# A change to a kernel

A Trainium2 kernel in Tile. Each change is traced through the code before it is run; then its result is given, and at the end why.

## The inputs

The reference program's inputs, by name, type and shape:

~~~text
x: float32 [16, 256, 256]
ctx_1024: float32 [16, 256, 256]
mask_BxS2_bk1: bool [16, 256]
L0_attn_A: float32 [64, 64]
L0_attn_Bm: float32 [256, 64]
L0_attn_W_imp: float32 [256, 64]
L0_attn_W_router: float32 [64, 256]
L0_attn_compress: float32 [64, 256, 128]
L0_attn_K: float32 [8192, 128]
L0_attn_V: float32 [8192, 256]
L0_xattn_Wq: float32 [256, 1024]
L0_xattn_Wkv: float32 [256, 2048]
L0_xattn_Wo: float32 [1024, 256]
L0_xattn_bo: float32 [256]
L0_ffn_controller: float32 [256, 32, 4]
L0_ffn_f1: float32 [256, 32, 4, 32]
L0_ffn_bias: float32 [32, 4, 32]
L0_ffn_f2: float32 [32, 4, 32, 256]
~~~

## The kernel

This version passes the check below. Parts that the changes do not touch are left out, as marked.

~~~python
from contextlib import ExitStack
from functools import partial
import concourse.bass as bass
import concourse.tile as tile
from concourse import mybir
from concourse._compat import with_exitstack
F32 = mybir.dt.float32
FR = mybir.dt.float32r
BF = mybir.dt.bfloat16
U32 = mybir.dt.uint32
U8 = mybir.dt.uint8
AF = mybir.ActivationFunctionType
ALU = mybir.AluOpType
AX = mybir.AxisListType
PSUM = bass.MemoryType.PSUM
DRAM = bass.MemoryType.DRAM
B, S, D, T = 16, 256, 256, 4096
NT = T // 128
R, NC, NK, SD = 128, 64, 8192, 64
H, DH = 16, 64
E5 = 148.4131591025766
EM5 = 0.006737946999085467
@with_exitstack
def decoder(ctx, tc, x, xT, cT, mT, A, AT, Bm, WiT, WrT, comp, KT, V, Wq, Wkv, Wo, bo,
            ctl, f1, fb, f2, ident, tie, bd4, out):
    nc = tc.nc
    vec, act, pool, pe, sp = nc.vector, nc.scalar, nc.gpsimd, nc.tensor, nc.sync
    def mm3(ps, lh, ll, rh, rl, start, stop):
        pe.matmul(ps, lh, rh, start=start, stop=False)
        pe.matmul(ps, lh, rl, start=False, stop=False)
        return pe.matmul(ps, ll, rh, start=False, stop=stop)
    cst = ctx.enter_context(tc.tile_pool(name="cst", bufs=1))
    dr = ctx.enter_context(tc.tile_pool(name="dr", bufs=1, space=DRAM))
    idt = cst.tile([128, 128], F32, name="idt")
    sp.dma_start(idt, ident)
    mhalf = cst.tile([128, 1], F32, name="mhalf")
    pool.memset(mhalf, -0.5)
    scd = dr.tile([128, 4096], F32, name="scd")
    wks = dr.tile([128, 2, 2, 2048], F32, name="wks")
    x1d = [dr.tile([256, D], F32, name=f"x1d{b}") for b in range(B)]
    x1td = [dr.tile([128, 2, S], F32, name=f"x1td{b}") for b in range(B)]
    khd = [dr.tile([2, 64, H, S], F32, name=f"khd{p}") for p in range(B // 2)]
    kld = [dr.tile([2, 128, 8, S], F32, name=f"kld{p}") for p in range(B // 2)]
    vsd = [dr.tile([512, 1024], F32, name=f"vsd{p}") for p in range(B // 2)]
    x2d = [dr.tile([256, D], F32, name=f"x2d{b}") for b in range(B)]
    pmd = [dr.tile([128, 256], F32, name=f"pmd{b}") for b in range(B)]
    itd = dr.tile([128, 128, D], F32, name="itd")
    def ln_stats(y, sm):
        st = sm.tile([128, 6], F32, name="ln_st", tag="ln_st")
        vec.bn_stats(st, y)
        mv = sm.tile([128, 2], F32, name="ln_mv", tag="ln_mv")
        vec.bn_aggr(mv, st)
        rs = sm.tile([128, 1], F32, name="ln_rs", tag="ln_rs")
        pool.tensor_scalar(rs, mv[:, 1:2], 1e-5, None, ALU.add)
        pool.tensor_tensor(rs, rs, mhalf, ALU.pow)
        return mv, rs
    def ln_apply(dst, y, st):
        vec.tensor_scalar(dst, y, st[0][:, 0:1], st[1], ALU.subtract, ALU.mult)
    def layernorm(dst, y, sm):
        ln_apply(dst, y, ln_stats(y, sm))
    def split(hdst, ldst, f):
        act.copy(hdst, f)
        pool.tensor_tensor(ldst, f, hdst, ALU.subtract)
    sc = cst.tile([128, 2, 128], F32, name="sc")
    xb = cst.tile([128, 2, 256], F32, name="xb")
    def load_xb(b):
        sp.dma_start(xb, xT[:, b * 256:(b + 1) * 256].rearrange("(c p) s -> p c s", p=128))
    def load_sc(b, src):
        v = src.rearrange("(q c b) (k r) -> c b q k r", c=2, b=B, r=128)
        return [sp.dma_start(sc[:, dc, :], v[dc, b]) for dc in range(2)][1]
    def routing(KTh, KTl):
        with ExitStack() as es:
            ent = lambda **k: es.enter_context(tc.tile_pool(**k))
# ... lines 74 to 80 left out
            bank = lambda p, tag: p.tile([128, 512], F32, name=tag, tag=tag)
            Tk = p1.tile([128, 2, 2, 64], F32, name="sq")
# ... lines 83 to 87 left out
            bm = p1.tile([128, 2, 64], F32, name="bm")
            sp.dma_start(bm, Bm.rearrange("(c p) n -> p c n", p=128))
            wr = p1.tile([128, 2, 64], F32, name="wr")
            sp.dma_start(wr, WrT.rearrange("(c p) n -> p c n", p=128))
            xf = p1.tile([128, 8, 2, 512], F32, name="xf")
            xl = xf.rearrange("p g c t -> p (g c t)")
            for g in range(8):
                sp.dma_start(xf[:, g], xT[:, g * 512:(g + 1) * 512].rearrange("(c p) t -> p c t", p=128))
            wit = p1.tile([64, 256], F32, name="wit")
            sp.dma_start(wit, WiT)
            hpm = p1.tile([128, 2, 16, 32], F32, name="hpm")
            pool.memset(hpm, 0.0)
            w2 = p1.tile([128, 32], F32, name="w2")
            pool.memset(w2, 0.0)
            def load_comp(c, cf=None):
                if cf is None:
                    cf = cp.tile([128, 2048], F32, name="cf")
                sp.dma_start(cf, comp[:, c * 2048:(c + 1) * 2048])
                cfs.append(cf)
            cfs = []
            for c in range(5):
                load_comp(c)
            sq = [Tk]
            for k in range(7):
                t0 = sq[-1]
                ps = bank(ps_c, "chain")
                pe.matmul(ps[:, 0:128], t0[0:64, 1], t0[0:64, 0].rearrange("p a e -> p (a e)"), start=True, stop=True)
                pe.matmul(ps[:, 128:256], t0[0:64, 0], t0[0:64, 1].rearrange("p a e -> p (a e)"), start=True, stop=True)
                t1 = p1.tile([128, 2, 2, 64], F32, name=f"sq{k}")
# ... lines 117 to 119 left out
            for k in range(4):
                p, pp = sq[2 * k], sq[2 * k + 1]
                t = p1.tile([128, 2, 64], F32, name=f"sk{k}")
# ... lines 123 to 129 left out
            u = p1.tile([128, 2048], F32, name="u0")
# ... lines 131 to 137 left out
            hT = p1.tile([64, 16], F32, name="hT")
            last = {}
            u0 = u
            for k in range(4):
# ... lines 142 to 145 left out
                for hf in range(nh):
# ... lines 147 to 152 left out
                    if k < 3:
                        if hf == 0:
                            u = p1.tile([128, n], F32, name=f"u{k + 1}")
# ... lines 156 to 159 left out
            er = p1.tile([128, NT, 64], F32, name="er")
            mx = p1.tile([128, NT], F32, name="mx")
            def prefer(g, after):
# ... lines 163 to 168 left out
                rs = p1.tile([128, 512], F32, name="rs", bufs=2)
# ... lines 170 to 196 left out
            nm = p1.tile([128, 1], F32, name="nm")
            vec.tensor_reduce(nm, ips[:, 0:256], AX.X, ALU.max)
            vec.tensor_scalar(nm, nm, -1.0, None, ALU.mult)
            il = u1[:, 0:256]
            ss = p1.tile([128, 1], F32, name="ss")
# ... lines 202 to 205 left out
            load_xb(0)
            load_comp(6, xl[:, 4096:6144])
            load_comp(7, xl[:, 6144:8192])
            for c in range(8):
                kf = kp.tile([128, 1024], F32, name="kf", bufs=3)
                sl = slice(c * 1024, c * 1024 + 1024)
                sp.dma_start(kf, KT[:, sl])
                with tc.issue_after(ex.ins):
                    act.copy(KTh[:, sl], kf)
                pool.tensor_tensor(KTl[:, sl], kf, KTh[:, sl], ALU.subtract)
            vec.reciprocal(mx, mx)
            tps = bank(ps_a, "hps")
            for hf in range(2):
                pe.transpose(tps[:, hf * 128:(hf + 1) * 128], il[:, hf * 128:(hf + 1) * 128], idt)
            vec.tensor_tensor(hpm.rearrange("p h (j i) q -> p h j (i q)", j=4)[:, :, :, 0:100:33],
                              tps[:, 0:256].rearrange("p (h j i) -> p h j i", h=2, j=4)[:, :, :, 0:4],
                              mx.rearrange("p (j i h) -> p h j i", h=2, i=4), ALU.mult)
            nps = bank(ps_a, "vps")
            for i in range(4):
                for hf in range(2):
                    for j in range(4):
                        b = j * 4 + i
                        pe.matmul(nps[j * 32:(j + 1) * 32, 0:64], hpm[:, hf, b, :], er[:, b * 2 + hf, :],
                                  start=(i == 0 and hf == 0), stop=(i == 3 and hf == 1), tile_position=(0, j * 32))
            nw = p1.tile([128, 2, 64], F32, name="nw")
            rn = p1.tile([128, 1], F32, name="rn")
            vec.tensor_reduce(rn, nps[:, 0:64], AX.X, ALU.add)
            vec.scalar_tensor_tensor(rn, ss, 1e-8, rn, ALU.mult, ALU.add)
            vec.reciprocal(rn, rn)
            vec.tensor_scalar(nw, nps[:, 0:64].unsqueeze(1).broadcast_to([128, 2, 64]), rn, None, ALU.mult)
            wps = bank(ps_a, "hps")
            pe.transpose(wps[:, 0:128], nw.rearrange("p a n -> p (a n)"), idt)
            for g in range(2):
                r = slice(g * 64, g * 64 + 64)
                vec.tensor_copy(w2[r, g * 16:g * 16 + 16].rearrange("n (j i) -> n j i", i=4),
                                wps[r, 0:128].rearrange("n (j q) -> n j q", j=4)[:, :, 0:4])
            for c in range(8):
                so = xl[:, c * 512:(c + 1) * 512]
                ps = bank(ps_s, "scp")
                for q in range(4):
                    pe.matmul(ps[q * 32:(q + 1) * 32, :], w2, cfs[c][:, q * 512:(q + 1) * 512], start=True, stop=True,
                              tile_position=(0, q * 32))
                if c % 2:
                    act.copy(so, ps)
                else:
                    vec.tensor_copy(so, ps)
                if c in (3, 7):
                    if c == 7:
                        load_sc(0, xl[:, 0:4096])
                    sl = slice(c * 512 - 1536, c * 512 + 512)
                    sp.dma_start(scd[:, sl], xl[:, sl])
    def layer_a(wqh, wql):
        with ExitStack() as es:
            ent = lambda **k: es.enter_context(tc.tile_pool(**k))
            kp = ent(name="a_k", bufs=1, side="right")
            KTh = kp.tile([128, NK], FR, name="KTh")
            KTl = kp.tile([128, NK], FR, name="KTl")
            routing(KTh, KTl)
            ssp = [ent(name=f"a_s{k}", bufs=1) for k in range(2)]
            wp = ent(name="a_w", bufs=2)
            gp = ent(name="a_g", bufs=12)
            tp = ent(name="a_t", bufs=1)
            sm = ent(name="a_sm", bufs=6)
            psS = ent(name="psS", bufs=2, space=PSUM)
            psP = ent(name="psP", bufs=2, space=PSUM)
            psQ = ent(name="psQ", bufs=1, space=PSUM)
            psT = ent(name="psT", bufs=1, space=PSUM)
            def evac_split(ps):
                f = tp.tile([128, 512], F32, name="sf", bufs=4)
                t = tp.tile([128, 2, 512], FR, name="st", bufs=2)
                act.copy(f, ps)
                split(t[:, 0, :], t[:, 1, :], f)
                return t.bitcast(F32)
            cts = [None]
            vw_ = {}
            def wkv_unit(c):
                f = tp.tile([128, 512], F32, name="sf", bufs=4)
                t = tp.tile([128, 2, 512], FR, name="st", bufs=2)
                dc, o = c // 4, (c % 4) * 512
                with tc.issue_after(scl[1].ins):
                    sp.dma_start(f, Wkv[dc * 128:(dc + 1) * 128, o:o + 512])
                with tc.issue_after(ev[0].ins):
                    split(t[:, 0, :], t[:, 1, :], f)
                sp.dma_start(wks[:, :, dc, o:o + 512], t.bitcast(F32))
            def wq_unit(c):
                f = tp.tile([128, 512], F32, name="sf", bufs=4)
                dc, o = c // 2, (c % 2) * 512
                sp.dma_start(f, Wq[dc * 128:(dc + 1) * 128, o:o + 512])
                split(wqh[:, dc, o:o + 512], wql[:, dc, o:o + 512], f)
            def load_pair(p):
                cth = tp.tile([128, 2, 512], FR, name="cth")
                ctl_ = tp.tile([128, 2, 512], FR, name="ctl")
                for dc in range(2):
                    f = tp.tile([128, 512], F32, name="sf", bufs=4)
                    sp.dma_start(f, cT[dc * 128:(dc + 1) * 128, p * 512:(p + 1) * 512])
                    split(cth[:, dc, :], ctl_[:, dc, :], f)
                cts[0] = cth, ctl_
            def k_unit(p, c):
                cth, ctl_ = cts[0]
                w = wp.tile([128, 2, 2, 128], FR, name="kw")
                sp.dma_start(w.bitcast(F32), wks[:, :, :, c * 128:(c + 1) * 128])
                ps = psP.tile([128, 512], F32, name="pj")
                for dc in range(2):
                    mm3(ps, w[:, 0, dc, :], w[:, 1, dc, :], cth[:, dc, :], ctl_[:, dc, :], dc == 0, dc == 1)
                t = evac_split(ps).rearrange("q l (b s) -> q l b s", b=2)
                for hp in range(2):
                    sp.dma_start(khd[p][:, :, 2 * c + hp, :].rearrange("b d s -> d b s"), t[hp * 64:(hp + 1) * 64, 0])
                sp.dma_start(kld[p][:, :, c, :].rearrange("b q s -> q b s"), t[:, 1])
            def v_unit(p, c, tt):
                cth, ctl_ = cts[0]
                if tt == 0:
                    vw_[c] = wp.tile([128, 2, 2, 256], FR, name="vw")
                    sp.dma_start(vw_[c].bitcast(F32), wks[:, :, :, 1024 + c * 256:1280 + c * 256])
                w = vw_[c]
                ps = psP.tile([128, 512], F32, name="pj")
                for k in range(2):
                    tk = slice(tt * 256 + k * 128, tt * 256 + k * 128 + 128)
                    for dc in range(2):
                        mm3(ps[:, k * 256:(k + 1) * 256], cth[:, dc, tk], ctl_[:, dc, tk],
                            w[:, 0, dc, :], w[:, 1, dc, :], dc == 0, dc == 1)
                f = tp.tile([128, 512], F32, name="sf", bufs=4)
                act.copy(f, ps)
                sp.dma_start(vsd[p][tt * 256:(tt + 1) * 256, c * 256:(c + 1) * 256].rearrange("(k q) n -> q k n", q=128),
                             f.rearrange("q (k n) -> q k n", k=2))
            def make_q(b):
                if b:
                    load_xb(b)
                    scl[b] = load_sc(b, scd)
                ps = psQ.tile([128, 512], F32, name="pq")
                for dc in range(2):
                    pe.matmul(ps[:, 0:256], sc[:, dc, :], xb[:, dc, :], start=(dc == 0), stop=(dc == 1))
                qh = tp.tile([128, 256], FR, name="qh", bufs=2)
                ql = tp.tile([128, 256], FR, name="ql", bufs=2)
                qf = tp.tile([128, 256], F32, name="qf")
                act.copy(qf, ps[:, 0:256])
                split(qh, ql, qf)
                qs[b] = qh, ql
            sqr = 1.0 / (float(R) ** 0.5)
            qs, s_, g_, y_, scl, ev, sl_ = {}, {}, {}, {}, {}, {}, {}
            def score_chunk(n, c):
                qh, ql = qs[n // 2]
                tk = slice((n % 2) * 128, (n % 2) * 128 + 128)
                if c == 0:
                    s_[n] = ssp[n % 2].tile([128, NK], F32, name="s")
                ps = psS.tile([128, 1024], F32, name="ss")
                for k in range(2):
                    o = slice(c * 1024 + k * 512, c * 1024 + k * 512 + 512)
                    sl_[n, c] = mm3(ps[:, k * 512:(k + 1) * 512], qh[:, tk], ql[:, tk], KTh[:, o], KTl[:, o], True, True)
                ev[n] = act.copy(s_[n][:, c * 1024:(c + 1) * 1024], ps)
            def topk_max(n):
                s = s_[n]
                m8 = sm.tile([128, 8], F32, name="m8")
                vec.max(m8, s)
                w = sm.tile([128, 8], F32, name="w")
                nm = sm.tile([128, 1], F32, name="nm")
                act.mul(nm, m8[:, 0:1], -sqr)
                sw = sm.tile([128, 1], F32, name="sw")
                act.activation(w, m8, AF.Exp, bias=nm, scale=sqr, accum_out=sw)
                g_[n] = m8, w, sw
            def topk_index(n):
                m8, w, sw = g_[n]
                i8 = sm.tile([128, 8], U32, name="i8")
                vec.max_index(i8, m8, s_.pop(n))
                vec.reciprocal(sw, sw)
                act.activation(w, w, AF.Copy, scale=sw)
                gs = []
                for k in range(8):
                    g = gp.tile([128, D], F32, name="g")
                    pool.indirect_dma_start(out=g, out_offset=None, in_=V,
                                            in_offset=bass.IndirectOffsetOnAxis(ap=i8[:, k:k + 1], axis=0))
                    gs.append(g)
                g_[n] = gs, w
            def load_x(n):
                y_[n] = tp.tile([128, D], F32, name="y", bufs=3)
                sp.dma_start(y_[n], x[n * 128:n * 128 + 128, :])
            def combine(n):
                gs, w = g_.pop(n)
                y = y_[n]
                if n == N - 1:
                    for k in range(8):
                        vec.scalar_tensor_tensor(y, gs[k], w[:, k:k + 1], y, ALU.mult, ALU.add)
                else:
                    for k in range(8):
                        act.activation(gs[k], gs[k], AF.Copy, scale=w[:, k:k + 1])
                        if k:
                            pool.tensor_tensor(gs[0], gs[0], gs[k], ALU.add)
                    vec.tensor_tensor(y, y, gs[0], ALU.add)
                sq = tp.tile([128, D], F32, name="sq")
                st = sm.tile([128, 4], F32, name="lst")
                act.activation(sq, y, AF.Copy, scale=-1.0 / (16 * D), accum_out=st[:, 0:1])
                act.activation(sq, y, AF.Square, scale=1.0 / 16, bias=st[:, 0:1], accum_out=st[:, 1:2])
                pool.tensor_scalar(st[:, 1:2], st[:, 1:2], 1e-5, None, ALU.add)
                pool.tensor_tensor(st[:, 1:2], st[:, 1:2], mhalf, ALU.pow)
                pool.tensor_scalar(st[:, 2:3], st[:, 0:1], st[:, 1:2], 16.0, ALU.mult, ALU.mult)
                y_[n] = y, st
            def finish(n):
                b, tt = n // 2, n % 2
                tk = slice(tt * 128, tt * 128 + 128)
                y, st = y_.pop(n)
                act.activation(y, y, AF.Identity, scale=st[:, 1:2], bias=st[:, 2:3])
                sp.dma_start(x1d[b][tk, :], y)
                ps = psT.tile([128, 512], F32, name="pt")
                for dc in range(2):
                    pe.transpose(ps[:, dc * 128:(dc + 1) * 128], y[:, dc * 128:(dc + 1) * 128], idt)
                f = tp.tile([128, 2, 128], F32, name="x1f", bufs=2)
                act.copy(f, ps[:, 0:256].rearrange("p (c t) -> p c t", c=2))
                sp.dma_start(x1td[b][:, :, tk], f)
            make_q(0)
            for c in range(8):
                score_chunk(0, c)
            make_q(1)
            N = 2 * B
            for n in range(N + 2):
                fill = []
                if n < N:
                    topk_max(n)
                    if n == 0:
                        for c in range(8):
                            wkv_unit(c)
                    if 20 <= n < 24:
                        wq_unit(n - 20)
                    if n % 4 == 0:
                        load_pair(n // 4)
                    p, r = n // 4, n % 4
# ... lines 430 to 434 left out
                for c in range(8):
                    if n + 1 < N:
                        score_chunk(n + 1, c)
                    if fill and c in (1, 2, 3, 5, 7):
                        g = sl_.get((n + 1 - 0, c))
                        with tc.issue_after(g.ins) if g else ExitStack():
                            fill.pop(0)()
                    if c == 5:
                        if 0 <= n - 2 < N:
                            finish(n - 2)
                        if 0 <= n - 1 < N:
# ... lines 446 to 448 left out
                while fill:
                    fill.pop(0)()
                if 0 <= n - 1 < N:
                    combine(n - 1)
                if n % 2 == 1 and (n + 1) // 2 + 1 < B:
                    make_q((n + 1) // 2 + 1)
    def layer_b(wqh, wql):
        with ExitStack() as es:
            ent = lambda **k: es.enter_context(tc.tile_pool(**k))
            lp = ent(name="b_l", bufs=4, side="right")
            ep = ent(name="b_e", bufs=4, side="right")
            e1 = ent(name="b_e1", bufs=2)
            cb = ent(name="b_c", bufs=1)
            up = ent(name="b_u", bufs=3)
            cw = ent(name="b_cw", bufs=1)
            op = ent(name="b_o", bufs=2)
            sm = ent(name="b_sm", bufs=2)
            psE = ent(name="psE", bufs=4, space=PSUM)
            psA = ent(name="psA", bufs=2, space=PSUM)
            psQ = ent(name="psQ", bufs=1, space=PSUM)
            psO = ent(name="psO", bufs=1, space=PSUM)
            mu = cb.tile([128, 2, 16], U8, name="mu")
            sp.dma_start(mu, mT.rearrange("(c p) b -> p c b", p=128))
            ub = cb.tile([128, 2, 16], F32, name="ub")
            vec.tensor_copy(ub, mu)
            vec.tensor_scalar(ub, ub, E5 - EM5, EM5, ALU.mult, ALU.add)
            vts = []
            for k in range(2):
                vts.append(cb.tile([128, 2, 512], F32, name=f"v{k}"))
            on = cb.tile([128, 32], F32, name="on")
            pool.memset(on, 1.0)
            qk, uz_, o_, x1_, z_, x1T, es_ = {}, {}, {}, {}, {}, {}, {}
            def load_batch(b):
                xh = e1.tile([128, 2, 256], FR, name="x1Th")
                xl = e1.tile([128, 2, 256], FR, name="x1Tl")
                xf = e1.tile([128, 2, 256], F32, name="x1Tf", bufs=1)
                sp.dma_start(xf, x1td[b])
                split(xh, xl, xf)
                x1T[b] = xh, xl
            def load_x1(b):
                x1 = op.tile([128, 2, D], F32, name="x1", bufs=3)
                sp.dma_start(x1, x1d[b].rearrange("(c p) d -> p c d", p=128))
                pool.tensor_tensor(x1, x1, bob.unsqueeze(1).broadcast_to([128, 2, D]), ALU.add)
                x1_[b] = x1
            def load_quarter(i):
                b, g = i // 4, i % 4
                p, k = b // 2, b % 2
                if g == 0:
                    load_batch(b)
                hs = slice(g * 4, g * 4 + 4)
                k1 = lp.tile([128, 4, 256], FR, name="k1")
                k2 = lp.tile([128, 2, 256], FR, name="k2")
                for hf in range(2):
                    sp.dma_start(k1.bitcast(F32)[hf * 64:(hf + 1) * 64], khd[p][k, :, hs, :])
                sp.dma_start(k2.bitcast(F32), kld[p][k, :, g * 2:g * 2 + 2, :])
                q1 = lp.tile([128, 2, 2, 256], FR, name="q1")
                xh, xl = x1T[b]
                ps = psQ.tile([128, 512], F32, name="pq")
                for c in range(2):
                    w = slice((2 * g + c) * 128, (2 * g + c) * 128 + 128)
                    for dc in range(2):
                        mm3(ps[:, c * 256:(c + 1) * 256], wqh[:, dc, w], wql[:, dc, w], xh[:, dc, :], xl[:, dc, :], dc == 0, dc == 1)
                pv = ps.rearrange("p (c s) -> p c s", c=2)
                rows = slice(0, 64), slice(64, 128)
                for hp in range(2):
                    act.copy(q1[rows[hp], hp], pv[rows[hp]])
                for hp in range(2):
                    vec.tensor_tensor(q1[rows[1 - hp], hp], pv[rows[hp]], q1[rows[hp], hp], ALU.subtract)
                qk[i] = q1, k1, k2
            def load_v(m):
                b, g = m // 2, m % 2
                p, o = b // 2, (b % 2) * 256
                sp.dma_start(vts[m % 2], vsd[p][o:o + 256, g * 512:(g + 1) * 512].rearrange("(c j) n -> j c n", j=128))
            def scores(m, pr):
                b = m // 2
                q1, k1, k2 = qk[2 * m + pr // 2]
                pq = pr % 2
                e = ep.tile([128, 1024], F32, name="e")
                pss = [psE.tile([128, 2, 256], F32, name=f"sps{a}", bufs=2) for a in range(2)]
                for jc in range(2):
                    j = slice(jc * 128, jc * 128 + 128)
                    for hp in range(2):
                        pe.matmul(pss[hp][:, jc, :], k1[:, pq * 2 + hp, j], q1[:, hp, pq, :], start=True, stop=False)
                    for hp in range(2):
                        hs = slice(hp * 64, hp * 64 + 64)
                        pe.matmul(pss[hp][:, jc, :], k2[hs, pq, j], q1[hs, hp, pq, :], start=False, stop=True)
                for hp in range(2):
                    act.activation(e.rearrange("p (c a s) -> p a c s", c=2, a=2)[:, hp], pss[hp], AF.Exp, scale=DH ** -0.5)
                for jc in range(2):
                    w = e[:, jc * 512:(jc + 1) * 512]
                    vec.tensor_scalar(w, w, ub[:, jc, b:b + 1], EM5, ALU.min, ALU.max)
                es = ep.tile([128, 512], F32, name="es")
                pool.tensor_tensor(es, e[:, 0:512], e[:, 512:1024], ALU.add)
                return e, es
            def weigh(m, pr, e, es):
                v = vts[m % 2]
                if pr == 0:
                    uz_[m] = up.tile([128, 4, 512], F32, name="uz")
                av = psA.tile([128, 512], F32, name="av")
                for jc in range(2):
                    for hp in range(2):
                        h = pr * 2 + hp
                        pe.matmul(av[hp * 64:(hp + 1) * 64, 0:256], v[:, jc, h * 64:(h + 1) * 64],
                                  e[:, jc * 512 + hp * 256:jc * 512 + hp * 256 + 256], start=(jc == 0), stop=(jc == 1))
                if pr % 2 == 0:
                    es_[m] = es
                    act.copy(uz_[m][:, pr, 0:256], av[:, 0:256])
                else:
                    for q in range(4):
                        pe.matmul(av[q * 32:(q + 1) * 32, 256:512], on, (es_[m], es)[q // 2][:, (q % 2) * 256:(q % 2) * 256 + 256],
                                  start=True, stop=True, tile_position=(0, q * 32))
                    act.copy(uz_[m][:, pr, 0:256], av[:, 0:256])
                    vec.reciprocal(uz_[m][:, pr, 256:512], av[:, 256:512])
                if pr == 3:
                    z_[m] = op.tile([128, 4, 256], F32, name="rz", bufs=2)
                    for q in range(4):
                        for k in range(2):
                            r = q % 2 * 64 + k * 32
                            sp.dma_start(z_[m][r:r + 32, q // 2::2, :], uz_[m][q * 32:q * 32 + 32, 1::2, 256:512])
            def norm(m):
                oh = op.tile([128, 4, 256], FR, name="oh", bufs=3)
                ol = op.tile([128, 4, 256], FR, name="ol", bufs=3)
                of = op.tile([128, 4, 256], F32, name="of", bufs=1)
                vec.tensor_tensor(of, uz_.pop(m)[:, :, 0:256], z_.pop(m), ALU.mult)
                split(oh, ol, of)
                o_[m] = oh, ol
            tl_ = {}
            def tail(b, qt):
                x1 = x1_[b]
                halves = [o_[2 * b], o_[2 * b + 1]]
                if qt == 0:
                    tl_[b] = [op.tile([128, 2, 256], FR, name="x2Th", bufs=1), op.tile([128, 2, 256], FR, name="x2Tl", bufs=1)], []
                ts_ = slice(qt * 128, qt * 128 + 128)
                ps = psO.tile([128, 512], F32, name="po")
                for c in range(8):
                    oh, ol = halves[c // 4]
                    mm3(ps[:, 0:256], oh[:, c % 4, ts_], ol[:, c % 4, ts_], woh[:, c, :], wol[:, c, :], c == 0, c == 7)
                y = op.tile([128, D], F32, name="y")
                vec.tensor_tensor(y, ps[:, 0:256], x1[:, qt, :], ALU.add)
                layernorm(y, y, sm)
                tl_[b][1].append(y)
            def tail_t(b, qt):
                x2T, ys = tl_[b]
                y = ys[qt]
                ts_ = slice(qt * 128, qt * 128 + 128)
                sp.dma_start(x2d[b][ts_, :], y)
                pt = psO.tile([128, 512], F32, name="po")
                for dc in range(2):
                    pe.transpose(pt[:, dc * 128:(dc + 1) * 128], y[:, dc * 128:(dc + 1) * 128], idt)
                ptv = pt[:, 0:256].rearrange("p (c t) -> p c t", c=2)
                act.copy(x2T[0][:, :, ts_], ptv)
                vec.tensor_tensor(x2T[1][:, :, ts_], ptv, x2T[0][:, :, ts_], ALU.subtract)
            def tail_r(b):
                x2T, _ = tl_.pop(b)
                ps = psO.tile([128, 512], F32, name="po")
                for dc in range(2):
                    mm3(ps[:, 0:256], cth[:, dc, :], ctl_[:, dc, :], x2T[0][:, dc, :], x2T[1][:, dc, :], dc == 0, dc == 1)
                lg = op.tile([128, 8, 32], F32, name="lg", bufs=1)
                vec.tensor_tensor(lg, ps[:, 0:256].rearrange("p (g t) -> p g t", t=32),
                                  tieb.unsqueeze(1).broadcast_to([128, 8, 32]), ALU.add)
                gm = sm.tile([128, 8], F32, name="gm")
                vec.tensor_reduce(gm, lg, AX.X, ALU.max)
                vec.tensor_tensor(lg, lg, gm.unsqueeze(2).broadcast_to([128, 8, 32]), ALU.is_equal)
                sp.dma_start(pmd[b], lg.rearrange("p g t -> p (g t)"))
            M = 2 * B
            pend = []
            jobs = {}
            for m in range(M):
                jobs.setdefault(4 * m + 10, []).append(partial(norm, m))
            for b in range(B):
                for k, f in enumerate((partial(tail, b, 0), partial(tail, b, 1), partial(tail_t, b, 0), partial(tail_t, b, 1),
                                       partial(tail_r, b))):
                    jobs.setdefault(8 * b + 15 + k, []).append(f)
            for i in range(2):
                load_quarter(i)
            load_v(0)
            for i in range(4 * M + 20):
                m, pr = i // 4, i % 4
                if i == 3:
                    cth = cw.tile([128, 2, 128], FR, name="cth")
                    ctl_ = cw.tile([128, 2, 128], FR, name="ctl")
                    f = e1.tile([128, 1024], F32, name="e")
                    fv = f[:, 0:256].rearrange("p (c n) -> p c n", c=2)
                    sp.dma_start(fv, ctl.rearrange("(c p) n -> p c n", p=128))
                    act.copy(cth, fv)
                    vec.tensor_tensor(ctl_, fv, cth, ALU.subtract)
                    bob = cw.tile([128, D], F32, name="bob")
                    sp.dma_start(bob, bo.rearrange("(a d) -> a d", a=1).broadcast_to([128, D]))
                    tieb = cw.tile([128, 32], F32, name="tieb")
                    sp.dma_start(tieb, tie.rearrange("(a d) -> a d", a=1).broadcast_to([128, 32]))
                    woh = cw.tile([128, 8, 256], FR, name="woh")
                    wol = cw.tile([128, 8, 256], FR, name="wol")
                    for c in range(2):
                        f = e1.tile([128, 1024], F32, name="e")
# ... lines 643 to 658 left out
    def layer_f():
        with ExitStack() as es:
            ent = lambda **k: es.enter_context(tc.tile_pool(**k))
# ... lines 662 to 670 left out
            m4 = wa.tile([128, 4], F32, name="m4", bufs=1)
            sp.dma_start(m4, bd4)
            fbt = wa.tile([128, 32], F32, name="fbt", bufs=1)
            sp.dma_start(fbt, fb)
            pm_, x2_, xs_, dsp_, dd_, w_, y_ = {}, {}, {}, {}, {}, {}, {}
            def load_x2(b):
                x2_[b] = wa.tile([128, 2, D], F32, name="x2")
                sp.dma_start(x2_[b], x2d[b].rearrange("(c p) d -> p c d", p=128))
            def disp(h, ehs, i):
# ... lines 680 to 682 left out
                if i == 0:
                    for eh in ehs:
                        dsp_[h, eh] = dps[eh].tile([128, 2, 64, 64], F32, name="dsp")
                if c == 0:
                    if b not in pm_:
                        pm_[b] = pp.tile([128, 256], F32, name=f"pm{b}")
                        sp.dma_start(pm_[b], pmd[b])
                    load_x2(b)
                xs = wa.tile([128, 2, D], FR, name="xs")
# ... lines 692 to 694 left out
                pt = psT.tile([128, 512], F32, name="pt")
                pe.transpose(pt[:, 0:n], pm_[b][er, tk], idt[er, er])
                bdt = wa.tile([128, 4, 128], FR, name="bdt", bufs=2)
# ... lines 698 to 700 left out
                if len(ehs) == 1:
                    ps = psX.tile([128, 2, 256], F32, name="px")
                    pss = [ps[:, dc] for dc in range(2)]
                else:
                    pss = [psX.tile([128, 512], F32, name="px") for dc in range(2)]
# ... lines 706 to 725 left out
            def load_w(h, k2):
                f1t = wk.tile([128, 2, 256], F32, name="f1t")
                sp.dma_start(f1t, f1[:, k2 * 256:(k2 + 1) * 256].rearrange("(c p) n -> p c n", p=128))
                f2t = wk.tile([128, 2, D], F32, name="f2t")
                sp.dma_start(f2t, f2[k2 * 256:(k2 + 1) * 256, :].rearrange("(c p) n -> p c n", p=128))
                w_[h, k2] = f1t, f2t
            def ffn(h, k2):
                eh = k2 // 8
                dsp = dsp_[h, eh]
                if k2 == 0:
                    dd_[h] = dd.tile([128, 64, D], F32, name="dd")
                f1t, f2t = w_.pop((h, k2))
                ps = psI.tile([128, 2, 64], F32, name="pi", padded_shape=[128, 2, 256])
# ... lines 739 to 745 left out
                inn = wk.tile([128, 2, 64], F32, name="inn", bufs=2)
                bd = wk.tile([128, 2, 2, 4, 32], F32, name="bd", bufs=2)
# ... lines 748 to 751 left out
                it = wk.tile([128, 2, 2, D], F32, name="it", bufs=3)
                for c in range(2):
                    pq = psX.tile([128, 512], F32, name="px")
# ... lines 755 to 764 left out
            def combine(h, j):
                b = h * 8 + j
                load_x2(b)
                y = wk.tile([128, 2, D], F32, name="y", bufs=3)
                ps = psT.tile([128, 512], F32, name="pt")
# ... lines 770 to 775 left out
                mv = sm.tile([128, 2, 2], F32, name="f_mv")
                for c in range(2):
                    st = sm.tile([128, 6], F32, name="f_st")
                    vec.bn_stats(st, y[:, c])
                    vec.bn_aggr(mv[:, c], st)
                rs = sm.tile([128, 2, 2], F32, name="f_rs")
# ... lines 782 to 786 left out
            def store(h, j):
                b = h * 8 + j
                y, rs = y_.pop(b)
                for c in range(2):
                    act.activation(y[:, c], y[:, c], AF.Identity, scale=rs[:, c, 0:1], bias=rs[:, c, 1:2])
                sp.dma_start(out[b * 256:(b + 1) * 256, :].rearrange("(c p) d -> p c d", p=128), y)
            def comb(h, f=None):
                for j in range(9):
                    if j < 8:
                        combine(h, j)
                    if j:
                        store(h, j - 1)
                    if f:
                        f(j)
            ws = [(h, k) for h in range(2) for k in range(16)]
            nw = 0
            def run(h, k):
                nonlocal nw
                while nw < min(len(ws), h * 16 + k + 4):
                    load_w(*ws[nw])
                    nw += 1
                ffn(h, k)
# ... lines 809 to 823 left out
    with tc.tile_pool(name="wq", bufs=1, side="right") as qp:
        wqh = qp.tile([128, 2, 1024], FR, name="wqh")
        wql = qp.tile([128, 2, 1024], FR, name="wql")
# ... lines 827 to 829 left out
def kernel(x, ctx_1024, mask_BxS2_bk1, L0_attn_A, L0_attn_Bm, L0_attn_W_imp, L0_attn_W_router, L0_attn_compress,
# ... lines 831 to 864 left out
    for name, v in host.items():
        v = np.ascontiguousarray(v)
        arrays[f"in_{name}_dram"] = v
        args.append(nc.dram_tensor(f"in_{name}_dram", v.shape, mybir.dt.from_np(v.dtype), kind="ExternalInput").ap())
    args.append(nc.dram_tensor("out_0_dram", (T, D), F32, kind="ExternalOutput").ap())
# ... lines 870 to 874 left out
~~~

## The check

Each version is built for the chip and then run in the instruction-level simulator with its race detector on. The run must end, and the outputs must be finite and agree with the reference within bounds. A version can fail by a data race, a semaphore race, a deadlock, NaN or inf, wrong values, a read of memory that it has not written, or a refusal by the build. The simulator fills memory that was never written with NaN and refuses most reads of bytes that still belong to an earlier tile. Tile gives a tile its slot at its first write; tiles of one tag take their slots in the order in which the code first writes them, while other ready work may be reordered; a deadlock over slots is found when the kernel is built.

## Change 1, to the kernel above

~~~diff
--- before.py
+++ after.py
@@ -18,6 +18,7 @@
 NT = T // 128
 R, NC, NK, SD = 128, 64, 8192, 64
 H, DH = 16, 64
+NQ = 6
 E5 = 148.4131591025766
 EM5 = 0.006737946999085467
 @with_exitstack
@@ -44,7 +45,8 @@
     vsd = [dr.tile([512, 1024], F32, name=f"vsd{p}") for p in range(B // 2)]
     x2d = [dr.tile([256, D], F32, name=f"x2d{b}") for b in range(B)]
     pmd = [dr.tile([128, 256], F32, name=f"pmd{b}") for b in range(B)]
-    itd = dr.tile([128, 128, D], F32, name="itd")
+    qd = [dr.tile([4, 128, 512], F32, name=f"qd{b}") for b in range(NQ)]
+    zd = [dr.tile([8, 256], F32, name=f"zd{m}") for m in range(2 * B)]
     def ln_stats(y, sm):
         st = sm.tile([128, 6], F32, name="ln_st", tag="ln_st")
         vec.bn_stats(st, y)
@@ -263,7 +265,7 @@
             routing(KTh, KTl)
             ssp = [ent(name=f"a_s{k}", bufs=1) for k in range(2)]
             wp = ent(name="a_w", bufs=2)
-            gp = ent(name="a_g", bufs=12)
+            gp = ent(name="a_g", bufs=10)
             tp = ent(name="a_t", bufs=1)
             sm = ent(name="a_sm", bufs=6)
             psS = ent(name="psS", bufs=2, space=PSUM)
@@ -341,7 +343,7 @@
                 split(qh, ql, qf)
                 qs[b] = qh, ql
             sqr = 1.0 / (float(R) ** 0.5)
-            qs, s_, g_, y_, scl, ev, sl_ = {}, {}, {}, {}, {}, {}, {}
+            qs, s_, g_, y_, scl, ev, sl_, x1T = {}, {}, {}, {}, {}, {}, {}, {}
             def score_chunk(n, c):
                 qh, ql = qs[n // 2]
                 tk = slice((n % 2) * 128, (n % 2) * 128 + 128)
@@ -390,7 +392,7 @@
                         if k:
                             pool.tensor_tensor(gs[0], gs[0], gs[k], ALU.add)
                     vec.tensor_tensor(y, y, gs[0], ALU.add)
-                sq = tp.tile([128, D], F32, name="sq")
+                sq = gs[1]
                 st = sm.tile([128, 4], F32, name="lst")
                 act.activation(sq, y, AF.Copy, scale=-1.0 / (16 * D), accum_out=st[:, 0:1])
                 act.activation(sq, y, AF.Square, scale=1.0 / 16, bias=st[:, 0:1], accum_out=st[:, 1:2])
@@ -407,14 +409,31 @@
                 ps = psT.tile([128, 512], F32, name="pt")
                 for dc in range(2):
                     pe.transpose(ps[:, dc * 128:(dc + 1) * 128], y[:, dc * 128:(dc + 1) * 128], idt)
-                f = tp.tile([128, 2, 128], F32, name="x1f", bufs=2)
+                f = tp.tile([128, 2, 128], F32, name="x1f", bufs=1)
                 act.copy(f, ps[:, 0:256].rearrange("p (c t) -> p c t", c=2))
-                sp.dma_start(x1td[b][:, :, tk], f)
+                if b < NQ:
+                    if tt == 0:
+                        x1T[b] = [tp.tile([128, 2, 2, 128], FR, name=f"x1T{l}", bufs=1) for l in range(2)]
+                    split(x1T[b][0][:, tt], x1T[b][1][:, tt], f)
+                else:
+                    sp.dma_start(x1td[b][:, :, tk], f)
+            def q_unit(b, g):
+                xh, xl = x1T[b]
+                ps = psP.tile([128, 512], F32, name="pj")
+                for c in range(2):
+                    w = slice((2 * g + c) * 128, (2 * g + c) * 128 + 128)
+                    for dc in range(2):
+                        mm3(ps[:, c * 256:(c + 1) * 256], wqh[:, dc, w], wql[:, dc, w], xh[:, :, dc, :], xl[:, :, dc, :], dc == 0, dc == 1)
+                f = tp.tile([128, 512], F32, name="sf", bufs=4)
+                act.copy(f, ps)
+                sp.dma_start(qd[b][g], f)
             make_q(0)
             for c in range(8):
                 score_chunk(0, c)
             make_q(1)
             N = 2 * B
+            nq = [0]
+            qpos = lambda n: ((4,) if 5 <= n < N and nq[0] < 4 * NQ else ())
             for n in range(N + 2):
                 fill = []
                 if n < N:
@@ -422,8 +441,8 @@
                     if n == 0:
                         for c in range(8):
                             wkv_unit(c)
-                    if 20 <= n < 24:
-                        wq_unit(n - 20)
+                    if 1 <= n < 5:
+                        wq_unit(n - 1)
                     if n % 4 == 0:
                         load_pair(n // 4)
                     p, r = n // 4, n % 4
@@ -439,6 +458,10 @@
                         g = sl_.get((n + 1 - 0, c))
                         with tc.issue_after(g.ins) if g else ExitStack():
                             fill.pop(0)()
+                    if c in qpos(n):
+                        with tc.issue_after(sl_[n + 1, c].ins) if n + 1 < N else ExitStack():
+                            q_unit(*divmod(nq[0], 4))
+                        nq[0] += 1
                     if c == 5:
                         if 0 <= n - 2 < N:
                             finish(n - 2)
@@ -475,8 +498,10 @@
             vts = []
             for k in range(2):
                 vts.append(cb.tile([128, 2, 512], F32, name=f"v{k}"))
-            on = cb.tile([128, 32], F32, name="on")
-            pool.memset(on, 1.0)
+            on = cb.tile([128, 2, 32], F32, name="on")
+            pool.memset(on, 0.0)
+            for r in range(2):
+                pool.memset(on[:, r, r * 16:r * 16 + 16], 1.0)
             qk, uz_, o_, x1_, z_, x1T, es_ = {}, {}, {}, {}, {}, {}, {}
             def load_batch(b):
                 xh = e1.tile([128, 2, 256], FR, name="x1Th")
@@ -493,7 +518,7 @@
             def load_quarter(i):
                 b, g = i // 4, i % 4
                 p, k = b // 2, b % 2
-                if g == 0:
+                if g == 0 and b >= NQ:
                     load_batch(b)
                 hs = slice(g * 4, g * 4 + 4)
                 k1 = lp.tile([128, 4, 256], FR, name="k1")
@@ -502,12 +527,16 @@
                     sp.dma_start(k1.bitcast(F32)[hf * 64:(hf + 1) * 64], khd[p][k, :, hs, :])
                 sp.dma_start(k2.bitcast(F32), kld[p][k, :, g * 2:g * 2 + 2, :])
                 q1 = lp.tile([128, 2, 2, 256], FR, name="q1")
-                xh, xl = x1T[b]
-                ps = psQ.tile([128, 512], F32, name="pq")
-                for c in range(2):
-                    w = slice((2 * g + c) * 128, (2 * g + c) * 128 + 128)
-                    for dc in range(2):
-                        mm3(ps[:, c * 256:(c + 1) * 256], wqh[:, dc, w], wql[:, dc, w], xh[:, dc, :], xl[:, dc, :], dc == 0, dc == 1)
+                if b < NQ:
+                    ps = lp.tile([128, 512], F32, name="qf", bufs=3)
+                    sp.dma_start(ps, qd[b][g])
+                else:
+                    xh, xl = x1T[b]
+                    ps = psQ.tile([128, 512], F32, name="pq")
+                    for c in range(2):
+                        w = slice((2 * g + c) * 128, (2 * g + c) * 128 + 128)
+                        for dc in range(2):
+                            mm3(ps[:, c * 256:(c + 1) * 256], wqh[:, dc, w], wql[:, dc, w], xh[:, dc, :], xl[:, dc, :], dc == 0, dc == 1)
                 pv = ps.rearrange("p (c s) -> p c s", c=2)
                 rows = slice(0, 64), slice(64, 128)
                 for hp in range(2):
@@ -537,39 +566,42 @@
                 for jc in range(2):
                     w = e[:, jc * 512:(jc + 1) * 512]
                     vec.tensor_scalar(w, w, ub[:, jc, b:b + 1], EM5, ALU.min, ALU.max)
-                es = ep.tile([128, 512], F32, name="es")
+                es = ep.tile([128, 512], F32, name="es", bufs=7)
                 pool.tensor_tensor(es, e[:, 0:512], e[:, 512:1024], ALU.add)
                 return e, es
             def weigh(m, pr, e, es):
                 v = vts[m % 2]
                 if pr == 0:
-                    uz_[m] = up.tile([128, 4, 512], F32, name="uz")
+                    uz_[m] = up.tile([128, 4, 256], F32, name="uz")
+                    es_[m] = []
+                es_[m].append(es)
                 av = psA.tile([128, 512], F32, name="av")
                 for jc in range(2):
                     for hp in range(2):
                         h = pr * 2 + hp
                         pe.matmul(av[hp * 64:(hp + 1) * 64, 0:256], v[:, jc, h * 64:(h + 1) * 64],
                                   e[:, jc * 512 + hp * 256:jc * 512 + hp * 256 + 256], start=(jc == 0), stop=(jc == 1))
-                if pr % 2 == 0:
-                    es_[m] = es
-                    act.copy(uz_[m][:, pr, 0:256], av[:, 0:256])
-                else:
-                    for q in range(4):
-                        pe.matmul(av[q * 32:(q + 1) * 32, 256:512], on, (es_[m], es)[q // 2][:, (q % 2) * 256:(q % 2) * 256 + 256],
-                                  start=True, stop=True, tile_position=(0, q * 32))
-                    act.copy(uz_[m][:, pr, 0:256], av[:, 0:256])
-                    vec.reciprocal(uz_[m][:, pr, 256:512], av[:, 256:512])
                 if pr == 3:
+                    for r in range(2):
+                        for q in range(4):
+                            pe.matmul(av[q * 32:(q + 1) * 32, 256:512], on[:, r, :],
+                                      es_[m][q % 2 * 2 + r][:, (q // 2) * 256:(q // 2) * 256 + 256],
+                                      start=(r == 0), stop=(r == 1), tile_position=(0, q * 32))
+                act.copy(uz_[m][:, pr, :], av[:, 0:256])
+                if pr == 3:
+                    es_.pop(m)
+                    zr = up.tile([128, 256], F32, name="zr", bufs=2)
+                    vec.reciprocal(zr, av[:, 256:512])
+                    sp.dma_start(zd[m], zr[0:128:16, :])
                     z_[m] = op.tile([128, 4, 256], F32, name="rz", bufs=2)
-                    for q in range(4):
-                        for k in range(2):
-                            r = q % 2 * 64 + k * 32
-                            sp.dma_start(z_[m][r:r + 32, q // 2::2, :], uz_[m][q * 32:q * 32 + 32, 1::2, 256:512])
+                    for hp in range(2):
+                        sp.dma_start(z_[m][hp * 64:hp * 64 + 64].rearrange("p a s -> p (a s)"),
+                                     zd[m][hp * 4:hp * 4 + 4, :].rearrange("(o a) s -> o (a s)", o=1).broadcast_to([64, 1024]))
             def norm(m):
                 oh = op.tile([128, 4, 256], FR, name="oh", bufs=3)
                 ol = op.tile([128, 4, 256], FR, name="ol", bufs=3)
                 of = op.tile([128, 4, 256], F32, name="of", bufs=1)
-                vec.tensor_tensor(of, uz_.pop(m)[:, :, 0:256], z_.pop(m), ALU.mult)
+                vec.tensor_tensor(of, uz_.pop(m), z_.pop(m), ALU.mult)
                 split(oh, ol, of)
                 o_[m] = oh, ol
             tl_ = {}
~~~

### Trace

1. The diff, in order.
 - `NQ = 6` is new. DRAM `itd` goes; `qd[b]` [4,128,512] and `zd[m]` [8,256] come.
 - `gp` goes from 12 to 10 slots. `sq` becomes `gs[1]`.
 - `x1f` goes from 2 slots to 1. For b < 6, `finish` splits into `x1T0` and `x1T1`, FR [128,2,2,128], `bufs=1`.
 - `q_unit(b, g)` reads them through tags `pj` and `sf` and writes `qd[b][g]`. `qpos` places one at c == 4 of each n from 5.
 - `wq_unit` moves from n = 20..23 to n = 1..4.
 - Layer B: `on` becomes [128,2,32]; `load_quarter` loads `qf` from `qd` when b < 6.
 - `es` gets 7 slots. `uz` shrinks to 256 columns, and `zr`, `zd` and broadcast loads into `rz` replace the eight copies.

2. Was `itd` read anywhere? Its printed occurrence is only the declaration. Most of lines 739 to 764 are left out, and the `it` tile there is in SBUF; nothing printed reads `itd`.

3. Space in layer A, per partition. `g` gives back 2 x 1 KiB, `sq` 1 KiB and `x1f` 1 KiB. The two `x1T` tags take 2 x 2 KiB. The net growth is 0 bytes. Layer B: `qf` +6 KiB, `es` +6 KiB, `zr` +2 KiB, `uz` -12 KiB, `on` +128 bytes. The net is about 2.1 KiB; the total cannot be formed from the printed lines.

4. Is `sq = gs[1]` clean? `pool.tensor_tensor(gs[0], gs[0], gs[1], ALU.add)` reads it before. The tile framework orders the ACT write after that read, and after the VectorE read in the N-1 branch. The output is scratch and has D columns. Closed.

5. Are `wqh` and `wql` written before `q_unit`? `wq_unit(0..3)` runs at n = 1..4, while the first `q_unit` is at n = 5. Each writes 512 of 1024 columns for dc = c // 2, so all four quarters are covered. Closed.

6. Shapes in `q_unit`: `x1T[b][0][:, tt]` is [128,2,128], equal to `f`. `xh[:, :, dc, :]` is [128, 2 (tt), 128], 256 moving columns in token order, into `ps[:, c*256:(c+1)*256]`. That is one bank. The two column groups are finished in sequence, so clearing the written-bits by the second start leaves complete data of the first. `qd[b][g]` holds what `ps` held before. Closed.

7. The new denominator. At pr == 3, quadrant q reads `es_[m][q%2*2 + r]`, half q // 2, and the `on[:, r]` columns place r at rows r*16..r*16+15. `zr[0:128:16]` has rows 2q+r, that is, (hp = q//2, pr = 2*(q%2)+r). `zd[m][hp*4 : hp*4+4]` is thus pr 0..3 of hp, which matches `rz` [64 rows, 4, 256]. Start at r = 0 clears the written-bits of each quadrant, whose columns 0:256 are already complete. All 32 rows get a nonzero sum over the two passes: rows 0-15 from r = 0 and rows 16-31 from r = 1. The reciprocal is finite. Closed. `es` holds four per m with 7 slots, released at pr == 3; the next m needs two more in flight before that, so this order has room.

8. Who frees the single `x1T` slot? A new `x1T[b]` is first written by `finish(2b)`, at n = 2b+2. Its readers are units 4b..4b+3. One unit is issued per n, so unit u falls at n = 5+u and batch b is read at n = 5+4b..8+4b.
 - b = 0: written at n = 2, 3; read at n = 5..8.
 - b = 1: first written at n = 4, before any reader of b = 0 in code order. The slot frees only after unit 3 at n = 8.
 - b = 5: first written at n = 12; needs unit 19, at n = 24.
 The question is whether later work can run ahead far enough each time.

9. Early trip, b = 1. The split of `finish(2)` waits and holds `x1f` (one slot). `finish(3)` has transposed into `pt` (one slot), and its copy waits for `x1f`. `finish(4)`, 5 and 6 cannot transpose, so they hold the three `y` slots. y7 cannot be loaded, so `combine(7)` waits and keeps its 8 `g` tiles. Unit 3 needs, by `issue_after(sl_[n + 1, c].ins)`, score chunk (9, 4), hence `s_[7]` released by `max_index(7)`. That depends on `m8` and an `i8` slot only, both available. Unit 3 can be scheduled, so no cycle here.

10. Middle trip, b = 3. `finish(6)` waits for unit 11 at n = 16, after chunk (17, 4), which needs `max_index(15)`. Held are y8..y10, with y11 stopped. The `g` tiles are 8 of n = 11 and 2 of n = 12, so `i8` of 12..15 are in use, four of six. Still possible.

11. Last trip, b = 5. `finish(10)`'s split waits for `x1T[4]`, read by units 16..19 at n = 21..24.
 - `x1f` is held by 10 and `pt` by 11; y12, y13 and y14 fill `y`. y15 has no slot.
 - `combine(15)` waits, so `g` holds 8 tiles of n = 15 and 2 of n = 16.
 - Gathers of 16 cannot finish, so `i8` of 16, 17, 18, 19, 20 and 21 are all unreleased: six of `sm`'s six.
 - `max_index(22)` has no `i8` slot, so `s_[22]` stays in the single slot of `a_s0`.
 - `s_[24]` cannot be written, so chunk (24, 4) cannot run.
 - Unit 18, at n = 23, is tied behind `sl_[24, 4]`; it cannot run, nor can unit 19 behind `sl_[25, 4]`.
 - Hence `x1T[4]` is never released, and the first item waits for ever.

12. Could the left-out lines open this? Lines 446 to 448 and 430 to 434 place `load_x`, `topk_index` and the fill. Wherever `topk_index` stands, its `i8` needs a slot and its gathers need `g`. `y15` needs a slot whether its load comes early or late. The only printed increment of `nq` is at c == 4, so units stay at one per n against two per n needed. Reordering of ready work cannot help, as each member of the cycle lacks a slot or a predecessor.

13. `load_quarter` for b < 6 reads `qd[b][g]`, which all 24 units write by n = 28; that needs the units to be scheduled, which step 11 excludes. The strided `zr` DMA steps partitions in dim 0, which is the form that the Trainium skill's DMA page allows.

14. Forecast. The data paths close, while the one-slot `x1T` tags fall further behind by two iterations per batch, and the backlog reaches `y`, `g`, `i8` and the score buffers. The cycle holds on any schedule that keeps first writes of a tag in code order, so the build should find a slot deadlock before anything runs.

Verdict before the run: it deadlocks (chance of passing: 6 in 100).

### Result

The version passed the check.

## Why change 1 passed

A near version was refused by the build:

~~~text
ValueError: Not enough space for pool "a_sm" with 1.125 kb per partition, max_allocated=0 in MemoryType.SB. There was 0.3125 kb per partition left
  Pool allocated at kernel.py:261
  line 903, in kernel: decoder(tc, *args)
~~~

From that version to this one:

~~~diff
--- before.py
+++ after.py
@@ -266,5 +266,5 @@
             ssp = [ent(name=f"a_s{k}", bufs=1) for k in range(2)]
             wp = ent(name="a_w", bufs=2)
-            gp = ent(name="a_g", bufs=11)
+            gp = ent(name="a_g", bufs=10)
             tp = ent(name="a_t", bufs=1)
             sm = ent(name="a_sm", bufs=6)
~~~

The riskiest places are two: the slot backlog behind single-slot `x1T`, and space.

At its tightest, the split of `finish(10)` waits for unit 19, which is issued at n = 24. `x1f` and `pt` are taken, y12 to y14 fill `y`, and y15 has no slot. `combine(15)` still runs its scaling and its `pool.tensor_tensor(gs[0], gs[0], gs[k], ALU.add)`, since neither touches `y`. That frees gs[2] to gs[7]; only gs[0] and gs[1] (`sq = gs[1]`) stay. Iterations 15 to 18 hold 8 of 10 `g` slots, and 19 takes the last 2. The `i8` tiles of 19 to 24 then fill six slots, so `max_index(23)` runs, frees the score buffer for `s_[25]`, and unit 19 follows. This count comes from the code; the pass shows only that no cycle arose.

Space is decided by the message and `gp`. One `g` slot is 256 x 4 bytes = 1 KiB. With `bufs=11`, `a_sm` needs 1.125 KiB and 0.3125 is left, 0.8125 short. `bufs=10` returns 1 KiB, so `a_sm` fits with 0.1875 KiB over. The near version's refusal says nothing about the backlog.

On a chip. No chip run of this version is shown, and a pass in the simulator leaves that open.

The trace in hindsight. Step 11 went wrong at "`combine(15)` waits, so `g` holds 8 tiles of n = 15 and 2 of n = 16". It treated `combine` as one unit that starts only with `y`. The printed loop `act.activation(gs[k], gs[k], AF.Copy, scale=w[:, k:k + 1])` and its Pool add need no `y`; the first use is `vec.tensor_tensor(y, y, gs[0], ALU.add)`. Counting two held tiles per iteration moves the first stuck `i8` from 16 to 19, and the sixth from 21 to 24, past the 23 that is needed. Steps 9 and 10 carry the same miscount, and steps 12 to 14 rest on it; step 12 calls each member of the cycle stuck without testing this. Step 13's exclusion of the units falls too.

Step 3 rightly found zero growth in layer A but did not ask what an eleventh `g` slot would cost. The arithmetic for layer B, 2.125 KiB, stands.

To carry over. When a tag is cut to one slot and its readers lag its writers, follow the backlog instruction by instruction: a helper that waits for one tile may already have run its other instructions and freed most of its slots.
